# A change to a kernel

A Trainium2 kernel in raw Bass. Each change is traced through the code before it is run; then its result is given, and at the end why.

## The inputs

From the reference program:

~~~python
kernel_name = 'mk_gnn_preln_d1_gnn_r32_d2c505'
_drawn_inputs = setup_inputs
def setup_inputs(seed: int=0):
    np.random.seed(seed)
    _w = jnp.asarray
    def _rec_inputs():
        import jax
        import jax.numpy as jnp
        _gk = jax.random.key(seed)
        x = -0.0003713 + 1 * jax.random.normal(jax.random.fold_in(_gk, 1), (50000, 128), jnp.float32)
        src = jax.random.randint(jax.random.fold_in(_gk, 2), (25000,), 0, 50000, jnp.int32)
        dst = jnp.minimum((50000 * jax.random.uniform(jax.random.fold_in(_gk, 3), (25000,)) ** 2.0).astype(jnp.int32), 49999)
        _o = jnp.argsort(dst, stable=True)
        src = src[_o]
        dst = dst[_o]
        edge_attr_128 = 5.93493e-05 + 1.00006 * jax.random.normal(jax.random.fold_in(_gk, 11), (25000, 128), jnp.float32)
        return (x, src, dst, edge_attr_128)
    x, src, dst, edge_attr_128 = _rec_inputs()
    def _L0_gnn_setup():
        import jax, jax.numpy as jnp
        import numpy as np
        N_NODES = 3125
        N_EDGES = 18750
        D = 128
        H = 256
        LN_EPS = 1e-05
        key = jax.random.key(seed)
        ks = jax.random.split(key, 8)
        x = jax.random.normal(ks[0], (N_NODES, D), dtype=jnp.float32)
        edge_index = jax.random.randint(ks[1], (2, N_EDGES), 0, N_NODES, dtype=jnp.int64)
        edge_attr = jax.random.normal(ks[2], (N_EDGES, D), dtype=jnp.float32)
        s1 = 1.0 / np.sqrt(H)
        s2 = 1.0 / np.sqrt(H)
        W1 = jax.random.uniform(ks[3], (H, H), jnp.float32, -s1, s1)
        b1 = jax.random.uniform(ks[4], (H,), jnp.float32, -s1, s1)
        W2 = jax.random.uniform(ks[5], (H, D), jnp.float32, -s2, s2)
        b2 = jax.random.uniform(ks[6], (D,), jnp.float32, -s2, s2)
        ln_gamma = jnp.ones((D,), jnp.float32)
        ln_beta = jnp.zeros((D,), jnp.float32)
        return {'x': x, 'edge_index': edge_index, 'edge_attr': edge_attr, 'W1': W1, 'b1': b1, 'W2': W2, 'b2': b2, 'ln_gamma': ln_gamma, 'ln_beta': ln_beta}
    _L0_gnn_all = _L0_gnn_setup()
    _L0_gnn_in = {k: v for k, v in _L0_gnn_all.items() if k in ('W1', 'b1', 'W2', 'b2', 'ln_gamma', 'ln_beta')}
    del _L0_gnn_all
    return {'x': x, 'src': src, 'dst': dst, 'edge_attr_128': edge_attr_128, 'L0_gnn_W1': _L0_gnn_in['W1'], 'L0_gnn_b1': _L0_gnn_in['b1'], 'L0_gnn_W2': _L0_gnn_in['W2'], 'L0_gnn_b2': _L0_gnn_in['b2'], 'L0_gnn_ln_gamma': _L0_gnn_in['ln_gamma'], 'L0_gnn_ln_beta': _L0_gnn_in['ln_beta']}
def setup_inputs(seed=0):
    import zlib
    import numpy as np
    out = dict(_drawn_inputs(seed))
    spreads = {'L0_gnn_ln_gamma': (1.0, 0.2), 'L0_gnn_ln_beta': (0.0, 0.1)}
    factors = {}
    for name, (base, spread) in spreads.items():
        noise = np.random.default_rng([zlib.crc32(name.encode()), seed]).standard_normal(out[name].shape)
        drawn = base * np.exp(spread * noise) if base else spread * noise
        out[name] = jnp.asarray(drawn.astype(out[name].dtype))
    for name, factor in factors.items():
        out[name] = (out[name] * factor).astype(out[name].dtype)
    return out
~~~

## The kernel

This version passes the check below. Parts that the changes do not touch are left out, as marked.

~~~python
# ... lines 1 to 3 stand in the diff
F32 = mybir.dt.float32
F32R = mybir.dt.float32r
F16 = mybir.dt.float16
BF16 = mybir.dt.bfloat16
I32 = mybir.dt.int32
U32 = mybir.dt.uint32
ALU = mybir.AluOpType
ACT = mybir.ActivationFunctionType
P = 128
TILES = 8
HALF = TILES // 2
BLOCK = P * TILES
RING = 3
X_RING = 6
X_AHEAD = 5
POWERS_LAG = 4
EPS = 1e-5
STREAMS = 4
# ... lines 22 to 40 stand in the diff
    def plus(self, d):
        return type(self)(self.n + d)
    def ring(self, size):
        return self.n % size
    def number(self, factor=1, more=0):
        return factor * self.n + more
    def group(self, size, factor=1, more=0):
        return factor * (self.n // size) + more
    def exists(self, count):
        return 0 <= self.n < count
    def is_number(self, n):
        return self.n == n
# ... lines 53 to 65 left out
def at_least(engine, semaphore, value):
    if value > 0:
        engine.wait_ge(semaphore, value)
def gnn_layer(nc, x, src, edge_attr, W1, b1, W2, b2, gamma, beta, out):
    nodes, D = x.shape
    edges = edge_attr.shape[0]
    H = W1.shape[1]
    assert D == P and H == 2 * P and nodes % TILES == 0
    NB = -(-nodes // BLOCK)
    LAST_ROWS = (nodes - (NB - 1) * BLOCK) // TILES
# ... lines 76 to 92 stand in the diff
            return ctx.enter_context(nc.sbuf_tensor(name, shape, dt))
        def psum(name, shape, dt=F32):
            return ctx.enter_context(nc.psum_tensor(name, shape, dt))
        def sem(name):
            return ctx.enter_context(nc.semaphore(name))
        spill = nc.dram_tensor("spill", (NB * BLOCK, D), F32, kind="Internal").ap()
        ident = sb("ident", [P, P], F32)
        ident16 = sb("ident16", [P, P], F16)
        swap16 = sb("swap16", [P, P], F16)
        before = sb("before", [P, P], F16)
# ... lines 103 to 139 stand in the diff
        slot_edge = sb("slot_edge", [P, NT], U32)
        slot_node = sb("slot_node", [P, NT], F32)
        first_part = sb("first_part", [P, HALF], F32)
        first_edge = sb("first_edge", [P, HALF], U32)
        no_edge = sb("no_edge", [P, 1], U32)
        spilled = sb("spilled", [P, 1], F32)
# ... lines 146 to 160 left out
        X = [sb(f"X{j}", [P, TILES, D], F32) for j in range(X_RING)]
        H0 = [sb(f"H0{j}", [P, TILES, D], F32) for j in range(RING)]
        R = [sb(f"R{j}", [P, TILES, D], F32) for j in range(RING)]
        G = [sb(f"G{j}", [P, TILES, D], F32) for j in range(RING)]
# ... lines 165 to 167 left out
        S = [sb(f"S{c}", [P, 2, HALF * P], F32) for c in range(2)]
# ... lines 169 to 182 left out
        za = psum("za", [P, 2, HALF * P])
        pre = [psum(f"pre{m}", [P, 512]) for m in range(2)]
        y = [psum(f"y{i}", [P, 512]) for i in range(4)]
        table, slot_word = y[0:2], y[2:4]
        counts = [pre[0][:], pre[1][:], za[:, 0, :], za[:, 1, :]]
        src_loaded, weights_loaded = sem("src_loaded"), sem("weights_loaded")
# ... lines 189 to 200 stand in the diff
        pool_step = sem("pool_step")
        spill_zeroed, spill_added = sem("spill_zeroed"), sem("spill_added")
        x_loaded = [sem(f"x_loaded{j}") for j in range(X_RING)]
        stored = [sem(f"stored{j}") for j in range(RING)]
        gathered = [[sem(f"gathered{j}{c}") for c in range(2)] for j in range(RING)]
        bn_done, small, powers_done = sem("bn_done"), sem("small"), sem("powers_done")
        h0_done, turn_done, hot_done, agg_done = sem("h0_done"), sem("turn_done"), sem("hot_done"), sem("agg_done")
        hi_done, lo_done = sem("hi_done"), sem("lo_done")
        pre_done, silu_done, y_done = sem("pre_done"), sem("silu_done"), sem("y_done")
        squares_done, biased = sem("squares_done"), sem("biased")
        xb_done, r_done, t_done, out_done = sem("xb_done"), sem("r_done"), sem("t_done"), sem("out_done")
        first_ready, words_read, tried = sem("first_ready"), sem("words_read"), sem("tried")
        first_gathered = [sem(f"first_gathered{t}") for t in range(HALF)]
        last_small, last_scaled = sem("last_small"), sem("last_scaled")
        last_out, y_tile, za_zeroed = sem("last_out"), sem("y_tile"), sem("za_zeroed")
        pool_passed, way_known, gathered_anew = sem("pool_passed"), sem("way_known"), sem("gathered_anew")
        def run_blocks(step):
            for n in range(NB):
                step(Block(n))
# ... lines 220 to 234 stand in the diff
        last_y = [y[2 * last.ring(2) + 1][:, 0:D], za[:, 0, 0:D], za[:, 1, 0:D], pre[0][:, 0:D]]
        block = ctx.enter_context(nc.Block())
        @block.sync
        def _(sp):
# ... lines 239 to 246 stand in the diff
                         allow_slow_non_contiguous=True).then_inc(weights_loaded, 16)
            sp.dma_start(gammas[:], gamma.partition_broadcast(P)).then_inc(weights_loaded, 16)
            sp.dma_start(betas[:], beta.partition_broadcast(P)).then_inc(weights_loaded, 16)
            sp.dma_start(b2f[:], b2.partition_broadcast(P)).then_inc(weights_loaded, 16)
            def load(b):
                at_least(sp, h0_done, b.half(0, 1, 2 - 2 * X_RING))
# ... lines 253 to 270 left out
            to = out[(NB - 1) * BLOCK:nodes, :].rearrange("(p t) d -> p t d", t=TILES)
            for c in range(2):
                s = slice(c * HALF, (c + 1) * HALF)
                sp.wait_ge(last_out, (c + 1) * HALF)
                for rows in LAST_PARTS:
                    sp.dma_start(to[rows, s, :], R[last.j][rows, s, :]).then_inc(stored[last.j], 16)
            for j in range(RING):
                sp.wait_ge(stored[j], 16 * (len(range(j, NB, RING)) + (j == last.j) * (2 * len(LAST_PARTS) - 1)))
        @block.gpsimd
        def _(pool):
            nc.gpsimd.memset(srci[:], OUTSIDE).then_inc(src_filled, 1)
            nc.gpsimd.memset(ident[:], 0.0).then_inc(pool_step, 1)
            nc.gpsimd.memset(before[:], 1.0).then_inc(pool_step, 1)
            pool.wait_ge(pool_step, 2)
            nc.gpsimd.affine_select(out=ident[:], in_=ident[:], compare_op=ALU.not_equal, fill=1.0, base=0,
                                    pattern=[[-1, P]], channel_multiplier=1).then_inc(pool_step, 1)
            nc.gpsimd.affine_select(out=before[:], in_=before[:], compare_op=ALU.is_gt, fill=0.0, base=0,
                                    pattern=[[1, P]], channel_multiplier=-1).then_inc(pool_step, 1)
            pool.wait_ge(pool_step, 4)
# ... lines 290 to 303 stand in the diff
            nc.gpsimd.tensor_copy(swap16[:, CAP:P], ident[:, 0:CAP])
            nc.gpsimd.iota(iota_node[:], [[1, P]], base=0, channel_multiplier=0, **small_iota)
            nc.gpsimd.iota(own_slot[:], [[1, 1]], base=0, channel_multiplier=1, **small_iota)
            done = nc.gpsimd.iota(own_node[:], [[BLOCK, NB], [1, TILES]], base=0, channel_multiplier=TILES, **small_iota)
            done.then_inc(late_const, 1)
            def add_up_spill():
# ... lines 310 to 314 left out
                pool.wait_ge(spill_zeroed, 16 * NB)
                with pool.Fori(0, edges // GROUP) as g:
                    first = pool.snap(g * GROUP)
                    with pool.Fori(0, GROUP) as i:
                        node = pool.value_load(src[bass.ds(first + i, 1)].rearrange("(a b) -> a b", a=1),
                                               min_val=0, max_val=nodes - 1)
                        pool.dma_start(spill[bass.ds(node, 1), :], edge_attr[bass.ds(first + i, 1), :],
                                       accum_op=ALU.add).then_inc(spill_added, 16)
# ... lines 323 to 395 left out
        @block.scalar
        def _(act):
            act.wait_ge(dve_const, 1)
            nc.scalar.activation(warm[:], neg_big[:], ACT.Silu)
            act.wait_ge(zeros_made, 1)
            for j in range(RING):
# ... lines 402 to 420 stand in the diff
            excess_of(1)
            act.wait_ge(weights_loaded, 16 * 6)
            nc.scalar.copy(w1h[:], w1f[:]).then_inc(w1h_ready, 1)
            for m in range(2):
                nc.scalar.activation(junk_w[:, m, :], w2f[:, m, :], ACT.Copy, scale=-1.0 / D, accum_out=w2mean[:, m:m + 1])
            nc.scalar.activation(junk_w[:, 2, :], b2f[:], ACT.Copy, scale=-1.0 / D, accum_out=b2mean[:]).then_inc(means_ready, 1)
# ... lines 427 to 429 left out
            nc.scalar.activation(b2c[:], b2f[:], ACT.Identity, bias=b2mean[:]).then_inc(w2c_ready, 1)
            def normalise(b, c):
                act.wait_ge(powers_done, b.number(1, 1))
                at_least(act, turn_done, b.half(c, 1, 1 - 2 * RING))
                at_least(act, r_done, b.number(1, 1 - RING))
                for t in range(c * HALF, (c + 1) * HALF):
                    done = nc.scalar.activation(H0[b.j][:, t, :], X[b.xj][:, t, :], ACT.Relu,
                                                bias=shift[b.j][:, t:t + 1], scale=rstd[b.ring(POWERS_LAG)][:, t:t + 1])
                done.then_inc(h0_done, 1)
# ... lines 439 to 445 left out
            def silu(b, c):
                w = slice(0, HALF * rows_of(b))
                for m in range(2):
                    act.wait_ge(pre_done, b.half(c, 2, m + 1))
                    at_least(act, y_done, b.half(c, 1, -1))
                    nc.scalar.activation(S[c][:, m, w], pre[m][:, w], ACT.Silu,
                                         bias=b1c[:, m:m + 1]).then_inc(silu_done, 1)
# ... lines 453 to 462 left out
            def bias(b, c):
# ... lines 464 to 470 left out
            def squares(b, c):
                p = b.ring(2)
                act.wait_ge(y_done, b.half(c, 1, 1))
                for t in range(HALF):
                    done = nc.scalar.activation(junk_sq[:, p, c * HALF + t, :], y[2 * p + c][:, t * D:(t + 1) * D], ACT.Square,
                                                scale=float(D) ** -0.5,
                                                accum_out=meansq[b.j][:, c * HALF + t:c * HALF + t + 1])
# ... lines 478 to 499 left out
            for t in range(HALF):
                act.wait_ge(y_tile, t + 1)
                done = nc.scalar.activation(junk_sq[:, last.ring(2), HALF + t, :], last_y[t], ACT.Square,
                                            scale=float(D) ** -0.5,
                                            accum_out=meansq[last.j][:, HALF + t:HALF + t + 1])
            done.then_inc(squares_done, 1)
        @block.tensor
# ... lines 507 to 514 stand in the diff
                                        zeros16[:].unsqueeze(1).to_broadcast([P, HALF, D]), start=True, stop=True)
            done.then_inc(slot_free, UNROLL)
            add = dict(start=False, stop=True, skip_group_check=True)
            pe.wait_ge(dve_const, 2)
# ... lines 519 to 541 stand in the diff
            pe.wait_ge(late_const, 1)
            for w in range(2):
                rows = slice(w * CAP, (w + 1) * CAP)
                for s in range(PAIRS):
                    to = ident16 if w == s else swap16
                    done = nc.tensor.matmul(slot_word[w][:, 0:NT], to[rows, :], words[rows, s, :], **add)
                done.then_inc(words_placed, 1)
# ... lines 549 to 552 left out
            def turn_h(b, c):
# ... lines 554 to 557 left out
                for t in range(HALF):
                    done = nc.tensor.transpose(za[:, 0, t * r:(t + 1) * r], H0[b.j][0:r, c * HALF + t, :],
                                               ident[0:r, 0:r])
                done.then_inc(turn_done, 1)
            def sum_edges(b, c):
                r = rows_of(b)
                first = b.is_number(0) and c == 0
# ... lines 565 to 569 left out
                for t in range(HALF):
                    if first:
                        pe.wait_ge(first_gathered[t], 16)
                    done = nc.tensor.matmul(za[:, 1, t * r:(t + 1) * r], G[b.j][:, c * HALF + t, :],
                                            HOT[b.j][:, c * HALF + t, 0:r], start=True, stop=True)
                done.then_inc(agg_done, 1)
            def layer1(b, c):
# ... lines 577 to 580 left out
                for m in range(2):
# ... lines 582 to 588 left out
                    for k in range(2):
                        done = nc.tensor.matmul(pre[m][:, w], w1h[:, k, cols], lo[c][:, k, w], start=False, stop=(k == 1))
                    done.then_inc(pre_done, 1)
            def zero_last():
                for w in range(2):
                    done = nc.tensor.matmul(last_y[1 + w], zeros16[:], zeros16[:], start=True, stop=True)
                done.then_inc(za_zeroed, 1)
            def layer2(b, c):
# ... lines 597 to 604 left out
                for t in range(HALF):
                    for m in range(2):
                        done = nc.tensor.matmul(places[t][0:r], S[c][:, m, t * r:(t + 1) * r],
# ... lines 608 to 638 left out
            layer2(Block(NB - 1), 1)
        @block.vector
        def _(dve):
            steps = [0]
            def link(instruction):
# ... lines 644 to 673 stand in the diff
                    at_least(dve, powers_done, b.number(1, -1))
                done = nc.vector.bn_stats(stats[b.ring(2)][:, t, :], X[b.xj][:, t, :])
                if t == TILES - 1:
                    done.then_inc(bn_done, 1)
            def powers(b):
                count = [0]
                def link_small(instruction):
                    count[0] += 1
                    instruction.then_inc(small, 1)
                    place = count[0] - 1
# ... lines 684 to 693 left out
                    dve.wait_ge(small, b.number(SMALLS, count[0]))
# ... lines 695 to 716 left out
                link_small(nc.vector.scalar_tensor_tensor(out=guess_sq[:], in0=guess[1][:], scalar=CUBIC,
                                                          in1=guess[1][:], op0=ALU.mult, op1=ALU.mult))
                link_small(nc.vector.tensor_tensor(out=guess_off[:], in0=guess_sq[:], in1=var[:], op=ALU.mult))
                link_small(nc.vector.scalar_tensor_tensor(out=guess_sq[:], in0=guess_off[:], scalar=-1.25 / CUBIC,
                                                          in1=guess_off[:], op0=ALU.add, op1=ALU.mult))
                link_small(nc.vector.scalar_tensor_tensor(out=rstd[b.ring(POWERS_LAG)][:], in0=guess_sq[:], scalar=1.875,
# ... lines 723 to 777 stand in the diff
                                        op=ALU.add).then_inc(totals_done, 1)
            total_of(0)
            dve.wait_ge(slot_free, EC + UNROLL)
            nc.vector.tensor_copy(words[:, 0, :], table[0][:, 0:NT]).then_inc(words_copied[0], 1)
# ... lines 782 to 811 stand in the diff
                                             scalar2=own_slot[:], op0=ALU.mult, op1=ALU.add))
            first_tables, other_tables = slice(0, FIRST_BLOCKS * TILES), slice(FIRST_BLOCKS * TILES, NT)
# ... lines 814 to 823 stand in the diff
                nc.vector.tensor_tensor(out=R[b.j][:], in0=X[b.xj][:],
                                        in1=betas[:].unsqueeze(1).to_broadcast([P, TILES, D]),
                                        op=ALU.add).then_inc(xb_done, 1)
            def one_hots(b):
                if b.is_number(FIRST_BLOCKS):
                    dve.wait_ge(slots_ready, 2)
                at_least(dve, agg_done, b.half(0, 1, 2 - 2 * RING))
                nc.vector.tensor_tensor(
# ... lines 832 to 834 left out
                    op=ALU.is_equal).then_inc(hot_done, 1)
# ... lines 836 to 841 left out
            def residual(b):
                dve.wait_ge(xb_done, b.number(1, 1))
                dve.wait_ge(h0_done, b.half(1, 1, 1))
                nc.vector.tensor_tensor(out=R[b.j][:], in0=H0[b.j][:], in1=R[b.j][:], op=ALU.add).then_inc(r_done, 1)
            def scale_tile(b, c, t):
                n = TILES + c * HALF + t
                done = nc.vector.scalar_tensor_tensor(
# ... lines 849 to 852 left out
            def scale(b, c):
# ... lines 854 to 856 left out
            def result(b, c):
# ... lines 858 to 860 left out
                nc.vector.tensor_tensor(out=R[b.j][:, s, :], in0=T[c][:], in1=R[b.j][:, s, :],
                                        op=ALU.add).then_inc(out_done, 1)
# ... lines 863 to 874 left out
            powers(Block(1))
            def step(b):
                split_low(b, 1)
                if b.is_number(0):
                    table_words(other_tables)
# ... lines 880 to 886 stand in the diff
                else:
                    for c in range(2):
                        scale(b.plus(-2), c)
                    for c in range(2):
                        result(b.plus(-2), c)
# ... lines 892 to 979 left out
~~~

## The check

Each version is built for the chip and then run in the instruction-level simulator with its race detector on. The run must end, and the outputs must be finite and agree with the reference within bounds. A version can fail by a data race, a semaphore race, a deadlock, NaN or inf, wrong values, a read of memory that it has not written, or a refusal by the build. The simulator fills memory that was never written with NaN and refuses most reads of bytes that still belong to an earlier tile. The race detector takes semaphore waits and drains, with what follows from them, as order. Queue order serves between TensorE's matmuls and transposes, except in the row-tile case below; on another engine it does not order a compute instruction's write after an earlier compute instruction's read, whatever the distance. It also counts as data races, when nothing orders them, two engines on one PSUM bank and 32-partition quadrant, reads included; two matmuls from different row tiles of one tiling mode into one bank and quadrant; and two Pool instructions in which different Q7 cores both read or both write the same 16 partitions, the cores being counted from each operand's start partition. A wait on an engine's compute instruction covers its earlier compute instructions. Most reads of SBUF or PSUM bytes last written under another tensor's name are refused, padding included.

## Change 1, to the kernel above

~~~diff
--- before.py
+++ after.py
@@ -1,3 +1,4 @@
+import math
 from contextlib import ExitStack
 import concourse.bass as bass
 from concourse import mybir
@@ -22,19 +23,17 @@
 PAIRS = 2
 CAP = P // PAIRS
 BIG = 128.0
-BATCH = 7
-SLOT_COLUMNS = 12
-UNROLL = 4 * BATCH
-LAG_TABLE = 2 * BATCH
-DVE_RANKS = (2, 9, 16)
-LAG_DVE_RANK = 4
-DVE_RANKS_FRONT = (2, 5, 8, 11)
-DVE_RANK_END = 193
+SORTED = 8
+UNROLL = 40
+LAG_SLOT = 8
+LAG_TABLE = 10
+WINDOW_SPREAD = 4.0
+WINDOW_MARGIN = 10.0
 RAMP = 3
-BATCH_END = 4
 RSQRT_SEED = 0x5F3759DF
 CUBIC = 0.375 ** 0.5
-OUTSIDE = 1 << 20
+OUTSIDE = (1 << 16) - 1
+COLUMN_BITS = 8
 class Item:
     def __init__(self, n):
         self.n = n
@@ -76,17 +75,24 @@
     LAST_PARTS = [rows for rows in (slice(0, LAST_ROWS // 16 * 16), slice(LAST_ROWS // 16 * 16, LAST_ROWS))
                   if rows.start < rows.stop]
     NT = NB * TILES
-    EC = -(-edges // P)
+    EC = next(n for n in range(-(-edges // P), edges + 1) if edges % n == 0 and n % SORTED == 0)
     FULL = edges // EC
-    REST = edges - FULL * EC
     FIRST_BLOCKS = 3
     SMALLS = 11
     STATISTICS_AT = {1: (0,), 2: (1,), 3: (2,), 4: (3,), 5: (4,), 6: (5,), 8: (6,), 9: (7,)}
     LAST_SMALLS = 9
-    assert all((place + LAG_DVE_RANK) % BATCH == BATCH - 1 for place in DVE_RANKS)
-    assert EC - BATCH + BATCH_END == DVE_RANK_END and NT % (BATCH * TILES) == 0
-    assert FULL % 16 and FULL > 16 and REST
+    assert FULL % 16 and 16 < FULL < P and EC < 1 << COLUMN_BITS and nodes <= OUTSIDE < 1 << 16
     assert EC % UNROLL == 0 and UNROLL % STREAMS == 0 and NT <= 512
+    def window(n):
+        middle = (n + 0.5) / EC
+        reach = WINDOW_SPREAD * math.sqrt(middle * (1.0 - middle) / EC) + WINDOW_MARGIN / EC
+        first = max(0.0, 1.0 - middle - reach) * nodes
+        final = min(1.0, 1.0 - middle + reach) * (nodes - 1)
+        return slice(int(first) // BLOCK * TILES, (int(final) // BLOCK + 1) * TILES)
+    WINDOWS = [window(n) for n in range(EC)]
+    WIDEST = max(w.stop - w.start for w in WINDOWS)
+    SORTS = [slice(0, SORTED)] + [slice(n, n + 2 * SORTED) for n in range(SORTED, EC, 2 * SORTED)]
+    assert SORTS[-1].stop == EC
     GROUP = max(n for n in range(1, 129) if edges % n == 0)
     with ExitStack() as ctx:
         def sb(name, shape, dt):
@@ -103,37 +109,40 @@
         others = sb("others", [P, P], F16)
         zeros16 = sb("zeros16", [P, P], F16)
         iota_tile = sb("iota_tile", [P, NT], F16)
-        iota_slot = sb("iota_slot", [P, SLOT_COLUMNS, CAP], F16)
+        iota_slot = sb("iota_slot", [P, STREAMS // PAIRS, CAP], F16)
+        own_row = sb("own_row", [P, 1], F32)
         iota_node = sb("iota_node", [P, P], F32)
         own_node = sb("own_node", [P, NT], F32)
         own_slot = sb("own_slot", [P, 1], F32)
         neg_big = sb("neg_big", [P, 1], F32)
-        neg_cap = sb("neg_cap", [P, 1], F32)
+        cap = sb("cap", [P, 1], F32)
         warm = sb("warm", [P, 1], F32)
-        zeros_rank = sb("zeros_rank", [P, NT], BF16)
         srci = sb("srci", [P, EC], I32)
-        tmp_a = sb("tmp_a", [P, EC], I32)
-        tmp_b = sb("tmp_b", [P, EC], I32)
-        tmp_c = sb("tmp_c", [P, EC], I32)
-        edge_no = sb("edge_no", [P, EC], I32)
-        edge_low = sb("edge_low", [P, EC], I32)
+        column_no = sb("column_no", [P, EC], I32)
+        keys = sb("keys", [P, EC], F32)
+        top = sb("top", [P, EC], F32)
+        top_i = sb("top_i", [P, EC], I32)
+        tile_high = sb("tile_high", [P, EC], I32)
+        tile_low = sb("tile_low", [P, EC], I32)
         tile_of = sb("tile_of", [P, EC], F32)
-        word = sb("word", [P, EC, 2], F16)
+        column_of = sb("column_of", [P, EC], I32)
+        node_low = sb("node_low", [P, EC], I32)
+        node_high = sb("node_high", [P, EC], I32)
+        word = [sb(f"word{w}", [P, EC], F32) for w in range(2)]
         rank = sb("rank", [P, EC], F32)
-        hot_tile = sb("hot_tile", [P, UNROLL, NT], F16)
-        is_slot = sb("is_slot", [P, BATCH, CAP], F16)
+        hot_tile = sb("hot_tile", [P, UNROLL, WIDEST], F16)
         hot_slot = sb("hot_slot", [P, UNROLL, 2, CAP], F16)
-        junk_rank = sb("junk_rank", [P, STREAMS, NT], BF16)
-        junk_rank_dve = sb("junk_rank_dve", [P, NT], BF16)
+        junk_rank = sb("junk_rank", [P, STREAMS, WIDEST], BF16)
         junk_excess = sb("junk_excess", [P, PAIRS, NT], BF16)
         counts_last = sb("counts_last", [P, PAIRS, NT], F16)
         total = sb("total", [P, PAIRS, NT], F16)
         excess = sb("excess", [P, PAIRS], F32)
         words = sb("words", [P, PAIRS, NT], F16)
-        w2i = sb("w2i", [P, NT], I32)
-        w2hi = sb("w2hi", [P, NT], I32)
-        w2lo = sb("w2lo", [P, NT], I32)
-        edge16 = sb("edge16", [P, NT], F32)
+        word_i = [sb(f"word_i{w}", [P, NT], I32) for w in range(2)]
+        edge_column = sb("edge_column", [P, NT], I32)
+        edge_row = sb("edge_row", [P, NT], I32)
+        part_low = sb("part_low", [P, NT], I32)
+        part_high = sb("part_high", [P, NT], I32)
         edge_f = sb("edge_f", [P, NT], F32)
         empty = sb("empty", [P, NT], F32)
         own_part = sb("own_part", [P, NT], F32)
@@ -189,12 +198,13 @@
         src_filled, slots_iota, late_const = sem("src_filled"), sem("slots_iota"), sem("late_const")
         pool_const, dve_const = sem("pool_const"), sem("dve_const")
         before_made, zeros_made = sem("before_made"), sem("zeros_made")
-        dve_step, words_made = sem("dve_step"), sem("words_made")
+        dve_step, sort_step = sem("dve_step"), sem("sort_step")
+        unpacked, fields_made, words_ready = sem("unpacked"), sem("fields_made"), sem("words_ready")
         w1h_ready, w1l_ready, means_ready, w2c_ready = sem("w1h_ready"), sem("w1l_ready"), sem("means_ready"), sem("w2c_ready")
         gather_zeroed = sem("gather_zeroed")
-        tile_hot, slot_step, slot_hot = sem("tile_hot"), sem("slot_step"), sem("slot_hot")
+        tile_hot, slot_hot = sem("tile_hot"), sem("slot_hot")
         counted, ranked, slot_free = sem("counted"), sem("ranked"), sem("slot_free")
-        ranked_dve, totals_done, excess_known = sem("ranked_dve"), sem("totals_done"), sem("excess_known")
+        totals_done, excess_known = sem("totals_done"), sem("excess_known")
         counts_done, counts_copied = sem("counts_done"), sem("counts_copied")
         words_copied, words_placed = [sem(f"words_copied{i}") for i in range(PAIRS)], sem("words_placed")
         spill_known, slots_ready = sem("spill_known"), sem("slots_ready")
@@ -220,15 +230,9 @@
         def run_columns(step, lag):
             for n in range(EC + lag):
                 step(Item(n))
-        DVE_COLUMNS = [n for n in range(EC) if n in DVE_RANKS_FRONT or n == DVE_RANK_END
-                       or (n >= LAG_TABLE and n % UNROLL in DVE_RANKS)]
-        ACT_COLUMNS = [n for n in range(EC) if n not in DVE_COLUMNS]
-        BATCHES = [slice(n, n + BATCH) for n in range(0, EC - BATCH, BATCH)]
-        BATCHES += [slice(EC - BATCH, EC - BATCH + BATCH_END), slice(EC - BATCH + BATCH_END, EC)]
-        def ranks(columns, stop):
-            return sum(n < stop for n in columns)
-        def batch_number(n):
-            return next(i for i, columns in enumerate(BATCHES) if columns.start <= n < columns.stop)
+        def width(column):
+            w = WINDOWS[column.number()]
+            return slice(0, w.stop - w.start)
         last = Block(NB - 1)
         def rows_of(b):
             return LAST_ROWS if b.is_number(NB - 1) else P
@@ -239,8 +243,6 @@
             sp.wait_ge(src_filled, 1)
             for at, to in ((0, FULL // 16 * 16), (FULL // 16 * 16, FULL)):
                 sp.dma_start(srci[at:to, :], src[at * EC:to * EC].rearrange("(p c) -> p c", c=EC)).then_inc(src_loaded, 16)
-            sp.dma_start(srci[FULL:FULL + 1, 0:REST],
-                         src[FULL * EC:edges].rearrange("(p c) -> p c", p=1)).then_inc(src_loaded, 16)
             sp.dma_start(w1f[:], W1.rearrange("(k p) h -> p k h", p=P)).then_inc(weights_loaded, 16)
             sp.dma_start(w2f[:], W2.rearrange("(k p) d -> p k d", p=P)).then_inc(weights_loaded, 16)
             sp.dma_start(b1c[:], b1.rearrange("(k p) -> p k", p=P),
@@ -290,14 +292,13 @@
             nc.gpsimd.affine_select(out=before[:], in_=before[:], compare_op=ALU.not_equal, fill=BIG, base=0,
                                     pattern=[[-1, P]], channel_multiplier=1).then_inc(before_made, 1)
             small_iota = dict(allow_small_or_imprecise_dtypes=True)
-            nc.gpsimd.iota(edge_no[:], [[1, EC]], base=0, channel_multiplier=EC)
+            nc.gpsimd.iota(column_no[:], [[1, EC]], base=1, channel_multiplier=0)
             done = nc.gpsimd.iota(iota_tile[:], [[1, NT]], base=0, channel_multiplier=0, **small_iota)
             done.then_inc(pool_const, 1)
-            by_side = iota_slot[:].rearrange("p (a s b) r -> p a s b r", s=STREAMS // PAIRS, b=PAIRS)
-            nc.gpsimd.iota(by_side[:, :, 0], [[0, SLOT_COLUMNS // STREAMS], [0, PAIRS], [1, CAP]],
-                           base=0, channel_multiplier=0, **small_iota)
-            nc.gpsimd.iota(by_side[:, :, 1], [[0, SLOT_COLUMNS // STREAMS], [0, PAIRS], [-1, CAP]],
-                           base=CAP - 1, channel_multiplier=0, **small_iota).then_inc(slots_iota, 1)
+            nc.gpsimd.iota(own_row[:], [[1, 1]], base=0, channel_multiplier=1, **small_iota)
+            nc.gpsimd.iota(iota_slot[:, 0], [[1, CAP]], base=0, channel_multiplier=0, **small_iota)
+            nc.gpsimd.iota(iota_slot[:, 1], [[-1, CAP]], base=CAP - 1, channel_multiplier=0,
+                           **small_iota).then_inc(slots_iota, 1)
             pool.wait_ge(tile_hot, STREAMS)
             nc.gpsimd.tensor_copy(ident16[:], ident[:])
             nc.gpsimd.tensor_copy(swap16[:, 0:CAP], ident[:, CAP:P])
@@ -402,19 +403,18 @@
                 done = nc.scalar.copy(G[j][:], zeros16[:].unsqueeze(1).to_broadcast([P, TILES, D]))
             done.then_inc(gather_zeroed, 1)
             def rank_of(column):
-                if column.number() in DVE_COLUMNS:
-                    return
                 s = column.ring(STREAMS)
                 act.wait_ge(counted, column.number(1, 1))
-                nc.scalar.activation(junk_rank[:, s, :], counts[s][:, 0:NT], ACT.Relu, bias=neg_big[:],
+                nc.scalar.activation(junk_rank[:, s, width(column)], counts[s][:, WINDOWS[column.number()]], ACT.Relu,
+                                     bias=neg_big[:],
                                      accum_out=rank[:, bass.ds(column.number(), 1)]).then_inc(ranked, 1)
             run_columns(rank_of, 0)
             act.wait_ge(counts_done, 1)
             nc.scalar.copy(counts_last[:], za[:, :, 0:NT]).then_inc(counts_copied, 1)
             def excess_of(s):
                 act.wait_ge(totals_done, s + 1)
-                nc.scalar.activation(junk_excess[:, s, :], total[:, s, :], ACT.Relu, bias=neg_cap[:],
-                                     accum_out=excess[:, s:s + 1]).then_inc(excess_known, 1)
+                nc.scalar.activation(junk_excess[:, s, :], total[:, s, :], ACT.Relu, bias=cap[:],
+                                     scale=-1.0, accum_out=excess[:, s:s + 1]).then_inc(excess_known, 1)
             excess_of(0)
             act.wait_ge(slot_free, EC + UNROLL)
             nc.scalar.copy(words[:, 1, :], table[1][:, 0:NT]).then_inc(words_copied[1], 1)
@@ -507,8 +507,8 @@
         def _(pe):
             pe.wait_ge(zeros_made, 1)
             for s in range(STREAMS):
-                nc.tensor.matmul(counts[s][:, 0:NT].rearrange("p (a b) -> p a b", a=BATCH), zeros16[:],
-                                 zeros16[:, 0:NT // BATCH].unsqueeze(1).to_broadcast([P, BATCH, NT // BATCH]),
+                nc.tensor.matmul(counts[s][:, 0:NT].rearrange("p (a b) -> p a b", a=TILES), zeros16[:],
+                                 zeros16[:, 0:NB].unsqueeze(1).to_broadcast([P, TILES, NB]),
                                  start=True, stop=True)
             for i in range(4):
                 done = nc.tensor.matmul(y[i][:].rearrange("p (t d) -> p t d", d=D), zeros16[:],
@@ -519,23 +519,20 @@
             def column_step(column):
                 early, late = column.plus(-STREAMS), column.plus(-LAG_TABLE)
                 if early.exists(EC):
-                    if early.number() in DVE_COLUMNS:
-                        pe.wait_ge(ranked_dve, ranks(DVE_COLUMNS, early.number(1, 1)))
-                    else:
-                        pe.wait_ge(ranked, ranks(ACT_COLUMNS, early.number(1, 1)))
-                    done = nc.tensor.matmul(counts[early.ring(STREAMS)][:, 0:NT], others[:],
-                                            hot_tile[:, early.ring(UNROLL), :], **add)
+                    pe.wait_ge(ranked, early.number(1, 1))
+                    done = nc.tensor.matmul(counts[early.ring(STREAMS)][:, WINDOWS[early.number()]], others[:],
+                                            hot_tile[:, early.ring(UNROLL), width(early)], **add)
                     if early.is_number(EC - 1):
                         done.then_inc(counts_done, 1)
                 if column.exists(EC):
                     pe.wait_ge(tile_hot, column.number(1, 1))
-                    nc.tensor.matmul(counts[column.ring(STREAMS)][:, 0:NT], before[:],
-                                     hot_tile[:, column.ring(UNROLL), :], **add).then_inc(counted, 1)
+                    nc.tensor.matmul(counts[column.ring(STREAMS)][:, WINDOWS[column.number()]], before[:],
+                                     hot_tile[:, column.ring(UNROLL), width(column)], **add).then_inc(counted, 1)
                 if late.exists(EC):
-                    pe.wait_ge(slot_hot, batch_number(late.number()) + 1)
-                    nc.tensor.matmul(table[late.ring(PAIRS)][:, 0:NT],
+                    pe.wait_ge(slot_hot, late.number(1, 1))
+                    nc.tensor.matmul(table[late.ring(PAIRS)][:, WINDOWS[late.number()]],
                                      hot_slot[:, late.ring(UNROLL)].rearrange("p w r -> p (w r)"),
-                                     hot_tile[:, late.ring(UNROLL), :], **add).then_inc(slot_free, 1)
+                                     hot_tile[:, late.ring(UNROLL), width(late)], **add).then_inc(slot_free, 1)
             run_columns(column_step, LAG_TABLE)
             for i in range(PAIRS):
                 pe.wait_ge(words_copied[i], 1)
@@ -644,30 +641,49 @@
                 steps[0] += 1
                 instruction.then_inc(dve_step, 1)
                 dve.wait_ge(dve_step, steps[0])
-            nc.vector.memset(neg_cap[:], -float(CAP))
+            nc.vector.memset(cap[:], float(CAP))
             nc.vector.memset(neg_big[:], -BIG).then_inc(dve_const, 1)
             nc.vector.memset(zeros16[:], 0.0).then_inc(zeros_made, 1)
-            nc.vector.memset(zeros_rank[:], 0.0)
             for j in range(RING):
                 nc.vector.memset(meansq[j][:], 1.0)
             dve.wait_ge(before_made, 1)
             nc.vector.tensor_scalar(out=others[:], in0=before[:], scalar1=-1.0, scalar2=1.0,
                                     op0=ALU.mult, op1=ALU.add).then_inc(dve_const, 1)
-            def bits(dst, a, s1, o1, s2, o2):
-                return nc.vector.tensor_scalar(out=dst[:], in0=a[:], scalar1=s1, scalar2=s2, op0=o1, op1=o2)
             shr, shl, band = ALU.logical_shift_right, ALU.logical_shift_left, ALU.bitwise_and
             dve.wait_ge(pool_const, 1)
-            bits(edge_low, edge_no, 15, band, 7, shl)
-            link(bits(tmp_c, edge_no, 4, shr, None, ALU.bypass))
-            nc.vector.tensor_scalar(out=word[:, :, 0], in0=tmp_c[:], scalar1=1.0, scalar2=None, op0=ALU.add)
-            dve.wait_ge(src_loaded, 16 * 3)
-            bits(tmp_a, srci, 10, shr, 3, shl)
-            link(bits(tmp_b, srci, TILES - 1, band, None, ALU.bypass))
-            link(nc.vector.tensor_tensor(out=tile_of[:], in0=tmp_a[:], in1=tmp_b[:], op=ALU.add))
-            def node_words():
-                link(bits(tmp_a, srci, 3, shr, P - 1, band))
-                nc.vector.tensor_tensor(out=word[:, :, 1], in0=tmp_a[:], in1=edge_low[:],
-                                        op=ALU.add).then_inc(words_made, 1)
+            dve.wait_ge(src_loaded, 16 * 2)
+            nc.vector.scalar_tensor_tensor(out=keys[:], in0=srci[:], scalar=float(1 << COLUMN_BITS), in1=column_no[:],
+                                           op0=ALU.mult, op1=ALU.add).then_inc(sort_step, 1)
+            def largest(n):
+                dve.wait_ge(sort_step, 2 * n + 1)
+                nc.vector.max(out=top[:, n * SORTED:(n + 1) * SORTED], in_=keys[:]).then_inc(sort_step, 1)
+            def strike(n):
+                dve.wait_ge(sort_step, 2 * n + 2)
+                nc.vector.match_replace(out=keys[:], in_to_replace=top[:, n * SORTED:(n + 1) * SORTED],
+                                        in_values=keys[:], imm_value=-1.0).then_inc(sort_step, 1)
+            def field(dst, at, s1, o1, s2, o2):
+                return nc.vector.tensor_scalar(out=dst[:, at], in0=top_i[:, at], scalar1=s1, scalar2=s2, op0=o1, op1=o2)
+            def as_integers(at, number):
+                dve.wait_ge(sort_step, 2 * (at.stop // SORTED))
+                nc.vector.tensor_copy(top_i[:, at], top[:, at]).then_inc(unpacked, 1)
+            def tile_fields(at, number):
+                dve.wait_ge(unpacked, 3 * number + 1)
+                field(tile_high, at, 10 + COLUMN_BITS, shr, 3, shl)
+                field(tile_low, at, COLUMN_BITS, shr, TILES - 1, band).then_inc(unpacked, 1)
+            def tiles(at, number):
+                dve.wait_ge(unpacked, 3 * number + 2)
+                nc.vector.tensor_tensor(out=tile_of[:, at], in0=tile_high[:, at], in1=tile_low[:, at],
+                                        op=ALU.add).then_inc(unpacked, 1)
+            def word_fields(at, number):
+                field(column_of, at, (1 << COLUMN_BITS) - 1, band, None, ALU.bypass)
+                field(node_low, at, 3 + COLUMN_BITS, shr, 7, band)
+                field(node_high, at, 6 + COLUMN_BITS, shr, 15, band).then_inc(fields_made, 1)
+            def words_of(at, number):
+                dve.wait_ge(fields_made, number + 1)
+                nc.vector.scalar_tensor_tensor(out=word[0][:, at], in0=node_low[:, at], scalar=float(1 << COLUMN_BITS),
+                                               in1=column_of[:, at], op0=ALU.mult, op1=ALU.add)
+                nc.vector.tensor_scalar(out=word[1][:, at], in0=node_high[:, at], scalar1=float(P), scalar2=own_row[:],
+                                        op0=ALU.mult, op1=ALU.add).then_inc(words_ready, 1)
             def statistics(b, t):
                 if t == 0:
                     dve.wait_ge(x_loaded[b.xj], b.x_lap(16, 16))
@@ -723,55 +739,61 @@
                                                           in1=guess[1][:], op0=ALU.add, op1=ALU.mult))
                 nc.vector.scalar_tensor_tensor(out=shift[b.j][:], in0=msum[:], scalar=-0.5, in1=rstd[b.ring(POWERS_LAG)][:, 0:TILES],
                                                op0=ALU.mult, op1=ALU.mult).then_inc(powers_done, 1)
-            def rank_of(column):
-                at_least(dve, ranked_dve, ranks(DVE_COLUMNS, column.number()))
-                dve.wait_ge(counted, column.number(1, 1))
-                nc.vector.scalar_tensor_tensor(
-                    out=junk_rank_dve[:], in0=counts[column.ring(STREAMS)][:, 0:NT], scalar=-BIG, in1=zeros_rank[:],
-                    op0=ALU.add, op1=ALU.max,
-                    accum_out=rank[:, bass.ds(column.number(), 1)]).then_inc(ranked_dve, 1)
-            def slot_batch(number, ranking=None):
-                columns = BATCHES[number]
-                many = columns.stop - columns.start
-                place = columns.start % UNROLL
-                if number == 0:
+            def sort_group(column):
+                return -(-(column.number(1, 1) - SORTED) // (2 * SORTED))
+            def sort_ahead(column):
+                here = sort_group(column)
+                place = column.number() - SORTS[here].start
+                if here + 1 < len(SORTS):
+                    if place == 0:
+                        largest(2 * here + 1)
+                    elif place == 1:
+                        strike(2 * here + 1)
+                    elif place == 2:
+                        largest(2 * here + 2)
+                    elif place == 3:
+                        as_integers(SORTS[here + 1], here + 1)
+                    elif place == 4:
+                        tile_fields(SORTS[here + 1], here + 1)
+                    elif place == 5:
+                        tiles(SORTS[here + 1], here + 1)
+                    elif place == 6 and here + 2 < len(SORTS):
+                        strike(2 * here + 2)
+                if place == 6:
+                    word_fields(SORTS[here], here)
+                elif place == 7:
+                    words_of(SORTS[here], here)
+            def one_hot_slots(column):
+                if column.is_number(0):
                     dve.wait_ge(slots_iota, 1)
-                    dve.wait_ge(words_made, 1)
-                dve.wait_ge(ranked, ranks(ACT_COLUMNS, columns.stop))
-                at_least(dve, ranked_dve, ranks(DVE_COLUMNS, columns.stop))
-                at_least(dve, slot_hot, number)
-                nc.vector.tensor_tensor(
-                    out=is_slot[:, 0:many], in0=iota_slot[:, place % STREAMS:place % STREAMS + many],
-                    in1=rank[:, columns].unsqueeze(2).to_broadcast([P, many, CAP]),
-                    op=ALU.is_equal).then_inc(slot_step, 1)
-                if ranking is not None:
-                    rank_of(ranking)
-                dve.wait_ge(slot_step, number + 1)
-                nc.vector.tensor_tensor(
-                    out=hot_slot[:, place:place + many],
-                    in0=is_slot[:, 0:many].unsqueeze(2).to_broadcast([P, many, 2, CAP]),
-                    in1=word[:, columns, :].unsqueeze(3).to_broadcast([P, many, 2, CAP]),
-                    op=ALU.mult).then_inc(slot_hot, 1)
+                dve.wait_ge(words_ready, sort_group(column) + 1)
+                dve.wait_ge(ranked, column.number(1, 1))
+                n = column.number()
+                for w in range(2):
+                    done = nc.vector.tensor_scalar(out=hot_slot[:, column.ring(UNROLL), w],
+                                                   in0=iota_slot[:, column.ring(STREAMS) // PAIRS],
+                                                   scalar1=rank[:, n:n + 1], scalar2=word[w][:, n:n + 1],
+                                                   op0=ALU.is_equal, op1=ALU.mult)
+                done.then_inc(slot_hot, 1)
             def column_step(column):
                 if column.exists(EC):
+                    sort_ahead(column)
+                    if column.number() == SORTS[sort_group(column)].start:
+                        dve.wait_ge(unpacked, 3 * sort_group(column) + 3)
                     dve.wait_ge(slot_free, column.number(1, 1))
-                    nc.vector.tensor_scalar(out=hot_tile[:, column.ring(UNROLL), :], in0=iota_tile[:],
+                    nc.vector.tensor_scalar(out=hot_tile[:, column.ring(UNROLL), width(column)],
+                                            in0=iota_tile[:, WINDOWS[column.number()]],
                                             scalar1=tile_of[:, bass.ds(column.number(), 1)], scalar2=None,
                                             op0=ALU.is_equal).then_inc(tile_hot, 1)
-                if column.is_number(BATCH):
-                    node_words()
-                ranking = column.plus(-LAG_DVE_RANK)
-                dve_rank = ranking.number() in DVE_COLUMNS
-                late = column.plus(1 - 2 * BATCH)
-                if column.ring(BATCH) == BATCH - 1 and late.exists(EC - BATCH):
-                    slot_batch(late.group(BATCH), ranking if dve_rank else None)
-                elif dve_rank:
-                    rank_of(ranking)
-                if column.is_number(EC + BATCH - 3):
-                    slot_batch(len(BATCHES) - 2)
-                if column.is_number(EC + BATCH - 1):
-                    slot_batch(len(BATCHES) - 1)
-            run_columns(column_step, BATCH)
+                late = column.plus(-LAG_SLOT)
+                if late.exists(EC):
+                    one_hot_slots(late)
+            largest(0)
+            strike(0)
+            as_integers(SORTS[0], 0)
+            tile_fields(SORTS[0], 0)
+            tiles(SORTS[0], 0)
+            run_columns(column_step, LAG_SLOT)
             dve.wait_ge(counts_copied, 1)
             def total_of(s):
                 nc.vector.tensor_tensor(out=total[:, s, :], in0=counts[s][:, 0:NT], in1=counts_last[:, s, :],
@@ -782,30 +804,40 @@
             total_of(1)
             def spill_flags():
                 dve.wait_ge(excess_known, PAIRS)
-                link(nc.vector.tensor_scalar(out=spilled[:], in0=excess[:, 0:1], scalar1=excess[:, 1:2], scalar2=0.5,
+                link(nc.vector.tensor_scalar(out=spilled[:], in0=excess[:, 0:1], scalar1=excess[:, 1:2], scalar2=2 * NT * CAP - edges + 0.5,
                                              op0=ALU.add, op1=ALU.is_ge))
                 nc.vector.tensor_copy(spilled_i[:], spilled[:]).then_inc(spill_known, 1)
                 nc.vector.tensor_scalar(out=kept[:], in0=spilled[:], scalar1=-1.0, scalar2=1.0,
                                         op0=ALU.mult, op1=ALU.add)
                 nc.vector.tensor_tensor(out=own_slot[:], in0=own_slot[:], in1=spilled[:], op=ALU.mult)
             def table_words(at):
-                nc.vector.tensor_copy(w2i[:, at], slot_word[1][:, at]).then_inc(words_read, 1)
+                nc.vector.tensor_copy(word_i[0][:, at], slot_word[0][:, at])
+                nc.vector.tensor_copy(word_i[1][:, at], slot_word[1][:, at]).then_inc(words_read, 1)
                 nc.vector.tensor_scalar(out=empty[:, at], in0=slot_word[0][:, at], scalar1=0.0,
-                                        scalar2=float(1 << 17), op0=ALU.is_equal, op1=ALU.mult)
-                nc.vector.tensor_scalar(out=edge16[:, at], in0=slot_word[0][:, at], scalar1=-1.0, scalar2=16.0,
-                                        op0=ALU.add, op1=ALU.mult).then_inc(words_read, 1)
+                                        scalar2=float(1 << 17), op0=ALU.is_equal, op1=ALU.mult).then_inc(words_read, 1)
                 dve.wait_ge(words_read, 2 + 2 * (at.start > 0))
-            def high_part(at):
-                nc.vector.tensor_scalar(out=w2hi[:, at], in0=w2i[:, at], scalar1=7, scalar2=None, op0=shr,
-                                        op1=ALU.bypass)
+            def edge_fields(at):
+                nc.vector.tensor_scalar(out=edge_column[:, at], in0=word_i[0][:, at], scalar1=(1 << COLUMN_BITS) - 1,
+                                        scalar2=None, op0=band, op1=ALU.bypass)
+                link(nc.vector.tensor_scalar(out=edge_row[:, at], in0=word_i[1][:, at], scalar1=P - 1, scalar2=None,
+                                             op0=band, op1=ALU.bypass))
+            def edge_numbers(at, to):
+                return nc.vector.scalar_tensor_tensor(out=to, in0=edge_row[:, at], scalar=float(EC),
+                                                      in1=edge_column[:, at], op0=ALU.mult, op1=ALU.add)
+            def or_nowhere(to, numbers, at):
+                return nc.vector.scalar_tensor_tensor(out=to, in0=numbers, scalar=-1.0, in1=empty[:, at],
+                                                      op0=ALU.add, op1=ALU.add)
             def slot_tables(at):
-                link(nc.vector.tensor_scalar(out=w2lo[:, at], in0=w2i[:, at], scalar1=P - 1, scalar2=None, op0=band,
-                                             op1=ALU.bypass))
-                nc.vector.tensor_tensor(out=edge_f[:, at], in0=edge16[:, at], in1=w2hi[:, at], op=ALU.add)
+                edge_numbers(at, edge_f[:, at])
+                nc.vector.tensor_scalar(out=part_low[:, at], in0=word_i[0][:, at], scalar1=COLUMN_BITS, scalar2=None,
+                                        op0=shr, op1=ALU.bypass)
+                link(nc.vector.tensor_scalar(out=part_high[:, at], in0=word_i[1][:, at], scalar1=7, scalar2=3,
+                                             op0=shr, op1=shl))
                 nc.vector.tensor_scalar(out=own_part[:, at], in0=own_node[:, at], scalar1=spilled[:], scalar2=None,
                                         op0=ALU.mult)
-                link(nc.vector.tensor_tensor(out=slot_node[:, at], in0=empty[:, at], in1=w2lo[:, at], op=ALU.add))
-                link(nc.vector.tensor_tensor(out=edge_f[:, at], in0=edge_f[:, at], in1=empty[:, at], op=ALU.add))
+                nc.vector.tensor_tensor(out=slot_node[:, at], in0=part_high[:, at], in1=part_low[:, at], op=ALU.add)
+                link(or_nowhere(edge_f[:, at], edge_f[:, at], at))
+                link(nc.vector.tensor_tensor(out=slot_node[:, at], in0=slot_node[:, at], in1=empty[:, at], op=ALU.add))
                 nc.vector.scalar_tensor_tensor(out=slot_edge[:, at], in0=edge_f[:, at], scalar=kept[:],
                                                in1=own_part[:, at], op0=ALU.mult, op1=ALU.add).then_inc(slots_ready, 1)
                 link(nc.vector.tensor_scalar(out=slot_node[:, at], in0=slot_node[:, at], scalar1=kept[:],
@@ -814,10 +846,10 @@
             dve.wait_ge(late_const, 1)
             dve.wait_ge(words_placed, 2)
             table_words(first_tables)
-            high_part(first_tables)
-            link(nc.vector.tensor_tensor(out=first_part[:], in0=edge16[:, 0:HALF], in1=empty[:, 0:HALF], op=ALU.add))
-            nc.vector.tensor_tensor(out=first_edge[:], in0=first_part[:], in1=w2hi[:, 0:HALF],
-                                    op=ALU.add).then_inc(first_ready, 1)
+            edge_fields(first_tables)
+            here = slice(0, HALF)
+            link(edge_numbers(here, first_part[:]))
+            or_nowhere(first_edge[:], first_part[:], here).then_inc(first_ready, 1)
             def x_plus_beta(b):
                 dve.wait_ge(x_loaded[b.xj], b.x_lap(16, 16))
                 at_least(dve, stored[b.j], b.lap(16))
@@ -880,7 +912,7 @@
                     for t in range(TILES):
                         statistics(Block(2), t)
                 elif b.is_number(1):
-                    high_part(other_tables)
+                    edge_fields(other_tables)
                     slot_tables(other_tables)
                     for t in range(TILES):
                         statistics(Block(4), t)
~~~

### Trace

1. The hunks, in order.
- Constants: batching is replaced by SORTED=8, UNROLL=40, LAG_SLOT=8, LAG_TABLE=10, window constants and OUTSIDE=65535.
- Shapes: EC becomes a divisor of the edges; WINDOWS, WIDEST and SORTS are new.
- Buffers: `keys`, `top`, `top_i`, field tiles, two F32 `word` tiles, `own_row`, `cap`; narrower `hot_tile` and `junk_rank`.
- Semaphores: `sort_step`, `unpacked`, `fields_made`, `words_ready` in; `words_made`, `slot_step`, `ranked_dve` out.
- SP: the partial source row goes. Pool: `column_no`, `own_row` and smaller `iota_slot`.
- ACT: ranks all columns over windows; excess is relu(CAP - total).
- PE: windowed count and table matmuls.
- DVE: sort, unpack, one-hot and decode code is rewritten.

2. Shapes. NB=49 and NT=392. EC is the first n from 196 with 25000%n==0 and n%8==0, which is 200; FULL=125. The asserts hold: 125%16=13, 200<256, 50000<=65535, 200%40=0. SORTS is 0:8, then twelve slices of 16, ending at 200. The largest key is 65535*256+200=16777160, below 2^24, so fp32 holds it exactly. The two source DMAs give 32, which matches `dve.wait_ge(src_loaded, 16 * 2)`.

3. Does the sort protocol line up? Keys give `sort_step` 1; `largest(0)` waits 1 and gives 2; `strike(0)` waits 2 and gives 3; `largest(1)` waits 3. `as_integers(SORTS[1], 1)` waits 2*(24//8)=6, supplied by `largest(2)`. `strike(2)` at place 6 gives 7, which `largest(3)` at column 8 needs. For here=11 the final strike is skipped and nothing waits for it. Keys are unique per partition through the column number, all at least 1, and the strike value is -1. Closed.

4. Unpacking. `sort_group` gives 0 for columns 0..7, 1 for 8..23, 12 for 184..199. Group g moves `unpacked` to 3g+1, 3g+2, 3g+3, each behind its wait. The shift by 18 gives src>>10, then shifted left by 3; (key>>8)&7 is the low tile part. The shift by 11 & 7 and by 14 & 15 split (src>>3)&127. Word 0 is at most 7*256+200=1992 and word 1 at most 15*128+127=2047, both exact in F16. `word_fields` at place 6 reads `top_i` after the group-start wait on `unpacked`. Closed.

5. Are all sources of `words_of` written before it? It issues:
`nc.vector.tensor_scalar(out=word[1][:, at], in0=node_high[:, at], scalar1=float(P), scalar2=own_row[:], ...)`.
`node_high` is covered by `dve.wait_ge(fields_made, number + 1)`. `own_row` is written by Pool:
`nc.gpsimd.iota(own_row[:], [[1, 1]], base=0, channel_multiplier=1, **small_iota)`.
This iota stands after `done.then_inc(pool_const, 1)`, so `dve.wait_ge(pool_const, 1)` does not include it. The next Pool increment after it is `slots_iota`, on the second `iota_slot` write. DVE waits for that only in `one_hot_slots`, when `column.is_number(0)`.

6. Trip by trip. DVE steps 0..7 have late = -8..-1, so `late.exists(EC)` is false and `one_hot_slots` is not called. Step 7 has here=0, place=7, so `sort_ahead` calls `words_of(SORTS[0], 0)` and reads `own_row`. Step 8 is the first with late=0 and performs `dve.wait_ge(slots_iota, 1)`. The read precedes that wait by one step.

7. Could another engine carry the order? Before step 7 DVE waits on `before_made` and `pool_const` (Pool increments placed before the iota), `src_loaded`, its own semaphores, and `slot_free`. `src_loaded` descends from `src_filled`, the first Pool instruction. `slot_free` up to 8 is met by the initial PE increment of 40, behind `zeros_made` only. PE later waits on `dve_const`, `tile_hot` and `ranked`; ACT's printed rank loop waits on `counted`. None descends from `own_row`. Pool's `pool.wait_ge(tile_hot, STREAMS)` orders Pool after DVE, the wrong direction. The Trainium skill's architecture overview says engines run in parallel and synchronise only through semaphores, so this RAW pair is unordered. Sorting probably lets the small iota finish first in time, so its values would likely be right, but no ordering edge exists.

8. Ring and deadlock. Column c waits `slot_free` >= c+1, meaning late matmul c-40 is done; column 40 needs 41. Late 199 reuses slot 39 of column 159, and column 199's wait for 200 covers late 159. PE late c-10 needs `slot_hot` c-9, issued at DVE step c-2. DVE's slot step c-8 needs rank c-8, whose count matmul depends on an earlier `tile_hot`. No cycle. `junk_rank` reuse after four columns is ordered through PE's `ranked` wait before the next count.

9. Windows. Column 0 covers tiles 360:392; column 100 has middle 0.5025 and reach about 0.191, covering 112:272; column 199 starts at 0. Padding tile is 63*8+7=511, outside every table. The bank clearing uses 8*49=392 columns. `before` plus `others` totals 1, so counts complete as before. Streams 0 and 2 share table 0 with opposite slot directions, likewise 1 and 3.

10. Excess. Without overflow the sum is 2*392*64-25000=25176; the threshold 25176.5 catches an overflow or an edge missed by a window. `cap` is set before the `neg_big` memset whose `dve_const` increment ACT waits for, and a wait on an engine's compute instruction covers its earlier compute ones. Closed.

11. Decode. `table_words` still increments `words_read` twice. The edge is row*200+column-1; an empty slot gives 131071, still far above 24999. The node is low + high*8 + empty. `link` separates dependent reads, and the in-place updates follow completed producers. `edge_fields(other_tables)` is linked before `slot_tables` uses it. The gather lines are left out.

12. Weighing. The arithmetic, sort and rings hold. The one fault is the unordered pair Pool write of `own_row` against DVE read in `words_of(SORTS[0], 0)`, present on every schedule because the `slots_iota` wait comes at step 8 and the read at step 7. Numeric failure is less likely, since the iota probably lands early. The forecast is that the race detector reports a data race on `own_row`.

Verdict before the run: it fails with a data race (chance of passing: 5 in 100).

### Result

The version failed with a data race.

~~~text
RaceCondition: Single-core race (core 0)
READ(own_row) without proper synchronization with prior op WRITE(own_row) which is Pool instruction #14, but this READ is only synchronized with Pool instructions through #13.
Prior Instruction I-317 :  PL Iota out=[dt.float32@own_row_set:[[1, 128], [1, 1]]] pattern=[[1, 1]] base=0 channel_multiplier=1 
Current Instruction I-10144 : DVE TensorScalarPtr out=[dt.float32@word1_set:[[200, 128], [1, 8]]] in=[dt.int32@node_high_set:[[200, 128], [1, 8]], 128, dt.float32@own_row_set:[[1, 128], [1, 1]]] op0=AluOpType.mult reverse0=False op1=AluOpType.add reverse1=False apply_transpose=False is_tensor_scalar_addr=False is_scalar_tensor_tensor=False is_tensor_tensor_scan=False negate_second_output=False  update:S[words_ready]++1
~~~

## Trying a fix

Steps 5 to 7 found this fault. The message's `READ(own_row)` is the DVE write of `word1`, synchronized with Pool through #13 only, while the `own_row` iota is #14. The `pool_const` wait must cover it; moving the iota ahead of that increment needs no new wait.

~~~diff
--- before.py
+++ after.py
@@ -294,7 +294,7 @@
             small_iota = dict(allow_small_or_imprecise_dtypes=True)
             nc.gpsimd.iota(column_no[:], [[1, EC]], base=1, channel_multiplier=0)
+            nc.gpsimd.iota(own_row[:], [[1, 1]], base=0, channel_multiplier=1, **small_iota)
             done = nc.gpsimd.iota(iota_tile[:], [[1, NT]], base=0, channel_multiplier=0, **small_iota)
             done.then_inc(pool_const, 1)
-            nc.gpsimd.iota(own_row[:], [[1, 1]], base=0, channel_multiplier=1, **small_iota)
             nc.gpsimd.iota(iota_slot[:, 0], [[1, CAP]], base=0, channel_multiplier=0, **small_iota)
             nc.gpsimd.iota(iota_slot[:, 1], [[-1, CAP]], base=CAP - 1, channel_multiplier=0,
~~~

`own_row` is now written before the instruction that increments `pool_const`, and DVE waits for that increment before it builds the keys, so every `words_of` follows the write. No semaphore count, buffer or wait changes, and no cycle can arise. The remaining risk is a second fault in the new sort, window or decode code that the first report hid; the printed rings and counts close, so a pass is likely. Chance of passing: 88 in 100.

The patched version passed the check.

The pass confirms, in the simulator and for the inputs it ran on, that no race on `own_row` remains and that no second fault showed behind it; the patched version was not run on a chip. The patch cures the fault: it supplies the missing order through the existing `pool_const` wait, adds no wait, and keeps the whole change. It gives up only that `pool_const` now also stands behind one more small iota. The `pool_const` wait is not the only one that could cover the write: a DVE wait for `slots_iota` before the first `words_of` would order the pair too, since that increment stands behind the iota on Pool and ahead of Pool's wait for `tile_hot` (not run).

## Why change 1 failed

The deciding rule comes from the stated check: semaphore waits, with what follows from them, make order, and a wait on an engine's compute instruction covers its earlier compute instructions, not its later ones. Before the change the words were built from `edge_no`, whose iota stood ahead of the `pool_const` increment.

On a chip the hazard is real: the Trainium skill's architecture overview calls unsynced access to the same memory a real hazard. A late iota would give wrong row numbers in `word[1]`. The sort work before the read makes that unlikely in time (not run).

The trace in hindsight. The forecast before the first run was right, and steps 5 to 7 decided it. The passing run bears out, for the simulator and the inputs it ran on, the sort counts, rings, windows and decoding of steps 3, 4 and 8 to 11, since the patched version differs from the failing one only in the iota's place. "The iota probably lands early" in step 12, like the similar remark in step 7, is a guess about timing that no run on a chip tests. Step 11 rested partly on the gather lines, which are left out.

To carry over. When a change adds a constant written by another engine's compute instruction, check that before its first read the reader has waited, directly or through other engines' waits, for the writing instruction or for a later compute instruction or explicit drain of the same engine; a wait one loop step after the first read orders nothing for that read.
